# A change to a kernel

A Trainium2 kernel in Tile for eight cores. Each change is traced through the code before it is run; then its result is given, and at the end why.

## The inputs

From the reference program:

~~~python
kernel_name = 'mk_sandwich_d1_jaxref_r8_21cedd'
_drawn_inputs = setup_float32
def setup_float32(seed: int=0):
    np.random.seed(seed)
    _w = jnp.asarray
    def _L0_attn_setup():
        import jax, jax.numpy as jnp
        import numpy as np
        B, S, H_DIM = (2, 256, 256)
        N_HEADS, D_HEAD = (16, 128)
        key = jax.random.key(0)
        k1, k2, k3 = jax.random.split(key, 3)
        x = jax.random.normal(k1, (B, S, H_DIM), dtype=jnp.float32)
        w_qkv = jax.random.normal(k2, (H_DIM, 3 * N_HEADS * D_HEAD), dtype=jnp.float32) * 0.02
        w_o = jax.random.normal(k3, (N_HEADS * D_HEAD, H_DIM), dtype=jnp.float32) * 0.02
        return {'x': x, 'w_qkv': w_qkv, 'w_o': w_o}
    _L0_attn_in = _L0_attn_setup()
    def _L0_ffn_setup():
        import jax, jax.numpy as jnp
        import numpy as np
        EPS = 1e-08
        def _bit_quant(w):
            scale = jnp.maximum(jnp.mean(jnp.abs(w)), EPS)
            w_ternary = jnp.clip(jnp.round(w / scale), -1.0, 1.0)
            return w + jax.lax.stop_gradient(w_ternary - w)
        key = jax.random.key(0)
        k = jax.random.split(key, 5)
        emb, dff = (256, 1024)
        B, S = (4, 256)
        x = jax.random.normal(k[0], (B, S, emb), dtype=jnp.float32)
        w1 = jax.random.normal(k[1], (dff, emb), dtype=jnp.float32) * 0.02
        b1 = jax.random.normal(k[2], (dff,), dtype=jnp.float32) * 0.02
        w2 = jax.random.normal(k[3], (emb, dff), dtype=jnp.float32) * 0.02
        b2 = jax.random.normal(k[4], (emb,), dtype=jnp.float32) * 0.02
        return {'x': x, 'w1': w1, 'b1': b1, 'w2': w2, 'b2': b2}
    _L0_ffn_in = _L0_ffn_setup()
    _d = {'L0_attn_x': _L0_attn_in['x'], 'L0_attn_w_qkv': _L0_attn_in['w_qkv'], 'L0_attn_w_o': _L0_attn_in['w_o'], 'L0_ffn_w1': _L0_ffn_in['w1'], 'L0_ffn_b1': _L0_ffn_in['b1'], 'L0_ffn_w2': _L0_ffn_in['w2'], 'L0_ffn_b2': _L0_ffn_in['b2']}
    _x0 = _d['L0_attn_x']
    _d['L0_attn_x'] = jax.random.normal(jax.random.fold_in(jax.random.key(0), 1), (1, 2048, 256), dtype=_x0.dtype)
    del _x0
    return _d
def setup_float32(seed=0):
    import zlib
    import numpy as np
    out = dict(_drawn_inputs(seed))
    spreads = {}
    factors = {'L0_ffn_b1': 64.0, 'L0_ffn_b2': 64.0}
    for name, (base, spread) in spreads.items():
        noise = np.random.default_rng([zlib.crc32(name.encode()), seed]).standard_normal(out[name].shape)
        drawn = base * np.exp(spread * noise) if base else spread * noise
        out[name] = jnp.asarray(drawn.astype(out[name].dtype))
    for name, factor in factors.items():
        out[name] = (out[name] * factor).astype(out[name].dtype)
    return out
def setup_inputs():
    return {k: jnp.asarray(v).astype(jnp.bfloat16) for k, v in setup_float32(0).items()}
~~~

## The kernel

This version passes the check below.

~~~python
import concourse.bass as bass
import concourse.tile as tile
from concourse import mybir
from concourse.masks import make_identity
from concourse.kernels.custom_comms.mesh import (
    tile_mesh_allgather_device,
    tile_mesh_alltoall_device,
)
F32 = mybir.dt.float32
BF16 = mybir.dt.bfloat16
ACTF = mybir.ActivationFunctionType
ALU = mybir.AluOpType
AX = mybir.AxisListType
GROUPS = [list(range(8))]
EPS = 1e-5
MAGIC = 12582912.0
def input_shard_spec():
    return {}
def kernel(tc, ins, outs):
    nc = tc.nc
    x, wqkv, wo = ins["L0_attn_x"], ins["L0_attn_w_qkv"], ins["L0_attn_w_o"]
    w1, b1, w2, b2 = (ins["L0_ffn_" + k] for k in ("w1", "b1", "w2", "b2"))
    x, wqkv, wo, w1, w2 = x[:, :, :], wqkv[:, :], wo[:, :], w1[:, :], w2[:, :]
    b1, b2 = b1[:], b2[:]
    out = outs[0][:, :, :]
    SC = 1.0 / float(128) ** 0.5
    pid = nc.partition_id()
    with (
        tc.sbuf_pool(name="const", bufs=1) as cp,
        tc.sbuf_pool(name="ppool", bufs=6) as pp,
        tc.sbuf_pool(name="work", bufs=4) as wk,
        tc.psum_pool(name="ps", bufs=3) as ps,
        tc.psum_pool(name="psm", bufs=1) as psm,
    ):
        def S(shape, dt, name):
            return cp.tile(shape, dt, name=name)
        xt = S([128, 16, 256], BF16, "xt")
        xv = x.flatten().rearrange("(p t h) -> p t h", p=128, t=16)
        for c in range(4):
            nc.sync.dma_start(out=xt[:, 4 * c:4 * c + 4, :], in_=xv[:, 4 * c:4 * c + 4, :])
        wqk = S([128, 2, 2, 256], BF16, "wqk")
        wv4 = wqkv.rearrange("(kt p) (s f) -> p kt s f", p=128, s=3)
        for s in range(2):
            nc.gpsimd.dma_start(out=wqk[:, :, s, :], in_=wv4[:, :, s, bass.ds(pid * 256, 256)])
        wv = S([128, 2, 2048], BF16, "wv")
        nc.gpsimd.dma_start(out=wv[:], in_=wv4[:, :, 2, :])
        wot = S([128, 16, 256], BF16, "wot")
        nc.gpsimd.dma_start(out=wot[:], in_=wo.rearrange("(h d) n -> d h n", d=128))
        w1t = S([128, 8, 256], BF16, "w1t")
        nc.sync.dma_start(out=w1t[:], in_=w1.rearrange("(t p) d -> p t d", p=128))
        w2t = S([128, 2, 1024], BF16, "w2t")
        nc.sync.dma_start(out=w2t[:], in_=w2.rearrange("(t p) f -> p t f", p=128))
        b1t = S([1, 1024], BF16, "b1t")
        nc.sync.dma_start(out=b1t[:], in_=b1.unsqueeze(0))
        b2t = S([1, 256], BF16, "b2t")
        nc.sync.dma_start(out=b2t[:], in_=b2.unsqueeze(0))
        nc.scalar.preload_act_table_set("natural_log_exp_and_others")
        ident = S([128, 128], BF16, "ident")
        make_identity(nc, ident[:])
        ones_row = S([1, 256], BF16, "ones_row")
        nc.vector.memset(ones_row[:], 1.0)
        ones_mat = S([128, 128], F32, "ones_mat")
        nc.vector.memset(ones_mat[:], 1.0 / (1024 * 256))
        epst = S([128, 1], F32, "epst")
        nc.vector.memset(epst[:], EPS)
        def layernorm_stats(src_list, n, name):
            mv = wk.tile([128, n, 2], F32, name=name + "_mv")
            for i, s in enumerate(src_list):
                st = wk.tile([128, 6], F32, name=name + "_st")
                nc.vector.bn_stats(out=st[:], in_=s)
                nc.vector.bn_aggr(out=mv[:, i, :], in_=st[:])
            ln = wk.tile([128, n], F32, name=name + "_ln")
            nc.scalar.activation(ln[:], mv[:, :, 1], ACTF.Ln, bias=epst[:])
            rs = wk.tile([128, n], F32, name=name + "_rs")
            nc.scalar.activation(rs[:], ln[:], ACTF.Exp, scale=-0.5)
            return mv, rs
        xn = S([128, 16, 256], BF16, "xn")
        xnT = S([128, 2, 2048], BF16, "xnT")
        qT = S([128, 2, 2048], BF16, "qT")
        kT = S([128, 2, 2048], BF16, "kT")
        for c in range(4):
            mv, rs = layernorm_stats([xt[:, 4 * c + i, :] for i in range(4)], 4, "l0")
            for i in range(4):
                t = 4 * c + i
                nc.vector.tensor_scalar(
                    out=xn[:, t, :], in0=xt[:, t, :], scalar1=mv[:, i, 0:1], scalar2=rs[:, i:i + 1],
                    op0=ALU.subtract, op1=ALU.mult)
            for kt in range(2):
                tp = ps.tile([128, 512], BF16, name="tp", tag="s")
                for i in range(4):
                    nc.tensor.transpose(tp[:, 128 * i:128 * i + 128], xn[:, 4 * c + i, 128 * kt:128 * kt + 128], ident[:])
                nc.any.tensor_copy(xnT[:, kt, 512 * c:512 * c + 512], tp[:])
            for h in range(2):
                for s, dst in ((0, qT), (1, kT)):
                    pq = ps.tile([128, 512], F32, name="pq", tag="s")
                    for kt in range(2):
                        nc.tensor.matmul(pq[:], lhsT=wqk[:, kt, s, 128 * h:128 * h + 128],
                                         rhs=xnT[:, kt, 512 * c:512 * c + 512], start=kt == 0, stop=kt == 1)
                    nc.any.tensor_copy(dst[:, h, 512 * c:512 * c + 512], pq[:])
        cacc = psm.tile([128, 32], F32, name="cacc", tag="cacc")
        csend = S([128, 8, 2, 2], F32, "csend")
        first = True
        for h in range(2):
            for q in range(16):
                P = pp.tile([128, 2048], BF16, name="P")
                zp = wk.tile([128, 2], F32, name="zp")
                for half in range(2):
                    sc = ps.tile([128, 1024], F32, name="sc", tag="s")
                    for j in range(2):
                        o = 1024 * half + 512 * j
                        nc.tensor.matmul(sc[:, 512 * j:512 * j + 512], lhsT=qT[:, h, 128 * q:128 * q + 128],
                                         rhs=kT[:, h, o:o + 512], start=True, stop=True)
                    nc.scalar.activation(P[:, 1024 * half:1024 * half + 1024], sc[:], ACTF.Exp, scale=SC,
                                         accum_out=zp[:, half:half + 1])
                z = wk.tile([128, 1], F32, name="z")
                nc.vector.tensor_tensor(z[:], zp[:, 0:1], zp[:, 1:2], ALU.add)
                rz = wk.tile([128, 1], F32, name="rz")
                nc.vector.reciprocal(rz[:], z[:])
                rzb = wk.tile([128, 1], BF16, name="rzb")
                nc.vector.tensor_copy(rzb[:], rz[:])
                for t in range(16):
                    nc.tensor.matmul(cacc[:, 16 * h + t:16 * h + t + 1], lhsT=P[:, 128 * t:128 * t + 128],
                                     rhs=rzb[:], start=first, stop=q == 15, skip_group_check=True)
                    first = False
            nc.vector.tensor_copy(csend[:, :, :, h], cacc[:, 16 * h:16 * h + 16].rearrange("p (r j) -> p r j", j=2))
        xo = S([128, 2, 256], F32, "xo")
        nc.gpsimd.tensor_copy(xo[:], xt[:, bass.ds(pid * 2, 2), :])
        xoT = S([128, 2, 256], BF16, "xoT")
        nc.gpsimd.tensor_copy(xoT[:], xnT[:, :, bass.ds(pid * 256, 256)])
        vT = S([128, 16, 256], BF16, "vT")
        for h in range(0, 16, 2):
            pv = psm.tile([128, 2, 256], F32, name="pv", tag="m")
            for i in range(2):
                for kt in range(2):
                    nc.tensor.matmul(pv[:, i, :], lhsT=wv[:, kt, 128 * (h + i):128 * (h + i) + 128], rhs=xoT[:, kt, :],
                                     start=kt == 0, stop=kt == 1)
            nc.vector.tensor_copy(vT[:, h:h + 2, :], pv[:])
        Y = S([128, 2, 16, 256], BF16, "Y")
        for h in range(16):
            py = psm.tile([128, 2, 256], F32, name="py", tag="m")
            for j in range(2):
                nc.tensor.matmul(py[:, j, :], lhsT=vT[:, h, 128 * j:128 * j + 128], rhs=wot[:, h, :], start=True, stop=True)
            nc.vector.tensor_copy(Y[:, :, h, :], py[:])
        def ternary(w, sview, name):
            asum = S([128, 1], F32, name + "as")
            nc.vector.tensor_reduce(asum[:], w, AX.X, ALU.add, apply_absolute_value=True)
            pt = psm.tile([128, 1], F32, name="pt", tag="m")
            nc.tensor.matmul(pt[:], lhsT=ones_mat[:], rhs=asum[:], start=True, stop=True)
            sc_ = S([128, 1], F32, name + "sc")
            nc.vector.tensor_scalar(out=sc_[:], in0=pt[:], scalar1=1e-8, scalar2=None, op0=ALU.max)
            inv = S([128, 1], F32, name + "inv")
            nc.vector.reciprocal(inv[:], sc_[:])
            nsc = S([128, 1], F32, name + "nsc")
            nc.vector.tensor_scalar(out=nsc[:], in0=sc_[:], scalar1=-1.0, scalar2=None, op0=ALU.mult)
            cl = wk.tile([128, 2048], F32, name="cl", bufs=1)
            nc.gpsimd.tensor_scalar(out=cl[:], in0=w, scalar1=sc_[:], scalar2=nsc[:], op0=ALU.min, op1=ALU.max)
            nc.gpsimd.tensor_scalar(out=cl[:], in0=cl[:], scalar1=inv[:], scalar2=MAGIC, op0=ALU.mult, op1=ALU.add)
            tern = S([128, 2048], BF16, name + "t")
            nc.gpsimd.tensor_scalar(out=tern[:], in0=cl[:], scalar1=-MAGIC, scalar2=1.0, op0=ALU.add, op1=ALU.mult)
            return tern
        w1q = ternary(w1t[:].rearrange("p t d -> p (t d)"), None, "w1")
        w2q = ternary(w2t[:].rearrange("p t f -> p (t f)"), None, "w2")
        w1T = S([128, 2, 8, 128], BF16, "w1T")
        for kt in range(2):
            for g in range(2):
                tp = psm.tile([128, 4, 128], BF16, name="tpw", tag="m")
                for i in range(4):
                    ft = 4 * g + i
                    nc.tensor.transpose(tp[:, i, :], w1q[:, ft * 256 + kt * 128:ft * 256 + kt * 128 + 128], ident[:])
                nc.vector.tensor_copy(w1T[:, kt, 4 * g:4 * g + 4, :], tp[:])
        w2T = S([128, 8, 256], BF16, "w2T")
        for g in range(4):
            tp = psm.tile([128, 2, 2, 128], BF16, name="tpw2", tag="m")
            for i in range(2):
                for dt in range(2):
                    ft = 2 * g + i
                    nc.tensor.transpose(tp[:, i, dt, :], w2q[:, dt * 1024 + ft * 128:dt * 1024 + ft * 128 + 128], ident[:])
            nc.vector.tensor_copy(w2T[:, 2 * g:2 * g + 2, :].rearrange("p i (dt d) -> p i dt d", dt=2), tp[:])
        crecv = S([128, 8, 4], F32, "crecv")
        tile_mesh_alltoall_device(tc, crecv[:], csend[:].rearrange("p r j h -> p r (j h)"), replica_groups=GROUPS)
        x1 = S([128, 2, 256], F32, "x1")
        x2 = S([128, 2, 256], BF16, "x2")
        x2T = S([128, 2, 256], BF16, "x2T")
        po = psm.tile([128, 2, 256], F32, name="po", tag="m")
        for j in range(2):
            for h in range(16):
                dg = wk.tile([128, 128], BF16, name="dg", bufs=8)
                nc.vector.tensor_scalar(out=dg[:], in0=ident[:], scalar1=crecv[:, h // 2, 2 * j + h % 2:2 * j + h % 2 + 1],
                                        scalar2=None, op0=ALU.mult)
                nc.tensor.matmul(po[:, j, :], lhsT=dg[:], rhs=Y[:, j, h, :], start=(h == 0 and j == 0), stop=h == 15,
                                 skip_group_check=True)
        mv, rs = layernorm_stats([po[:, j, :] for j in range(2)], 2, "l1")
        for j in range(2):
            t = wk.tile([128, 256], F32, name="lt")
            nc.vector.tensor_scalar(out=t[:], in0=po[:, j, :], scalar1=mv[:, j, 0:1], scalar2=rs[:, j:j + 1],
                                    op0=ALU.subtract, op1=ALU.mult)
            nc.vector.tensor_tensor(x1[:, j, :], t[:], xo[:, j, :], ALU.add)
        mv, rs = layernorm_stats([x1[:, j, :] for j in range(2)], 2, "l2")
        for j in range(2):
            nc.vector.tensor_scalar(out=x2[:, j, :], in0=x1[:, j, :], scalar1=mv[:, j, 0:1], scalar2=rs[:, j:j + 1],
                                    op0=ALU.subtract, op1=ALU.mult)
        tp = ps.tile([128, 2, 256], BF16, name="tp2", tag="s")
        for kt in range(2):
            for j in range(2):
                nc.tensor.transpose(tp[:, kt, 128 * j:128 * j + 128], x2[:, j, 128 * kt:128 * kt + 128], ident[:])
        nc.vector.tensor_copy(x2T[:], tp[:])
        gT = S([128, 8, 256], BF16, "gT")
        for g in range(2):
            ph = ps.tile([128, 4, 256], F32, name="ph", tag="s")
            for i in range(4):
                ft = 4 * g + i
                nc.tensor.matmul(ph[:, i, :], lhsT=b1t[:, 128 * ft:128 * ft + 128], rhs=ones_row[:], start=i % 2 == 0, stop=False,
                                 skip_group_check=True)
            for i in range(4):
                ft = 4 * g + i
                for kt in range(2):
                    nc.tensor.matmul(ph[:, i, :], lhsT=w1T[:, kt, ft, :], rhs=x2T[:, kt, :], start=False, stop=kt == 1,
                                     skip_group_check=True)
            nc.scalar.activation(gT[:, 4 * g:4 * g + 4, :], ph[:], ACTF.Gelu)
        pf = psm.tile([128, 2, 256], F32, name="pf", tag="m")
        for j in range(2):
            nc.tensor.matmul(pf[:, j, :], lhsT=ones_row[:, 0:128], rhs=b2t[:], start=j == 0, stop=False, skip_group_check=True)
            for ft in range(8):
                nc.tensor.matmul(pf[:, j, :], lhsT=gT[:, ft, 128 * j:128 * j + 128], rhs=w2T[:, ft, :], start=False, stop=ft == 7,
                                 skip_group_check=True)
        mv, rs = layernorm_stats([pf[:, j, :] for j in range(2)], 2, "l3")
        res = S([128, 512], BF16, "res")
        for j in range(2):
            t = wk.tile([128, 256], F32, name="lt")
            nc.vector.tensor_scalar(out=t[:], in0=pf[:, j, :], scalar1=mv[:, j, 0:1], scalar2=rs[:, j:j + 1],
                                    op0=ALU.subtract, op1=ALU.mult)
            nc.vector.tensor_tensor(res[:, 256 * j:256 * j + 256], t[:], x1[:, j, :], ALU.add)
        every = S([128, 8, 512], BF16, "every")
        tile_mesh_allgather_device(tc, every[:], res[:], "R p f -> S p R f", replica_groups=GROUPS)
        nc.sync.dma_start(out=out.flatten().rearrange("(p f) -> p f", p=128), in_=every[:].rearrange("p r f -> p (r f)"))
~~~

## The check

Each version is built for the chip and then run in the instruction-level simulator with its race detector on. The run must end, and the outputs must be finite and agree with the reference within bounds. A version can fail by a data race, a semaphore race, a deadlock, NaN or inf, wrong values, a read of memory that it has not written, or a refusal by the build. The simulator fills memory that was never written with NaN and refuses most reads of bytes that still belong to an earlier tile. Tile gives a tile its slot at its first write; tiles of one tag take their slots in the order in which the code first writes them, while other ready work may be reordered; a deadlock over slots is found when the kernel is built.

## Change 1, to the kernel above

~~~diff
--- before.py
+++ after.py
@@ -8,14 +8,17 @@
 )
 F32 = mybir.dt.float32
 BF16 = mybir.dt.bfloat16
+I32 = mybir.dt.int32
 ACTF = mybir.ActivationFunctionType
 ALU = mybir.AluOpType
 AX = mybir.AxisListType
+ET = mybir.EngineType
 GROUPS = [list(range(8))]
 EPS = 1e-5
 MAGIC = 12582912.0
+SC = 1.0 / float(128) ** 0.5
 def input_shard_spec():
-    return {}
+    return {"L0_attn_x": (None, ("core_a", "core_b", "hbm"), None)}
 def kernel(tc, ins, outs):
     nc = tc.nc
     x, wqkv, wo = ins["L0_attn_x"], ins["L0_attn_w_qkv"], ins["L0_attn_w_o"]
@@ -23,213 +26,322 @@
     x, wqkv, wo, w1, w2 = x[:, :, :], wqkv[:, :], wo[:, :], w1[:, :], w2[:, :]
     b1, b2 = b1[:], b2[:]
     out = outs[0][:, :, :]
-    SC = 1.0 / float(128) ** 0.5
-    pid = nc.partition_id()
+    V, A, PE, G = nc.vector, nc.scalar, nc.tensor, nc.gpsimd
     with (
         tc.sbuf_pool(name="const", bufs=1) as cp,
-        tc.sbuf_pool(name="ppool", bufs=6) as pp,
+        tc.sbuf_pool(name="ppool", bufs=7) as pp,
         tc.sbuf_pool(name="work", bufs=4) as wk,
         tc.psum_pool(name="ps", bufs=3) as ps,
         tc.psum_pool(name="psm", bufs=1) as psm,
+        tc.manual_schedule(engines={ET.PE, ET.Activation, ET.DVE, ET.Pool, ET.SP}),
     ):
         def S(shape, dt, name):
             return cp.tile(shape, dt, name=name)
-        xt = S([128, 16, 256], BF16, "xt")
-        xv = x.flatten().rearrange("(p t h) -> p t h", p=128, t=16)
-        for c in range(4):
-            nc.sync.dma_start(out=xt[:, 4 * c:4 * c + 4, :], in_=xv[:, 4 * c:4 * c + 4, :])
+        pid = nc.sync.partition_id()
+        xs = S([128, 2, 256], BF16, "xs")
+        xv = x.flatten().rearrange("(p t h) -> p t h", p=128, t=2)
+        nc.sync.dma_start(out=xs[:, 0, :], in_=xv[:, 0, :])
+        nc.scalar.dma_start(out=xs[:, 1, :], in_=xv[:, 1, :])
+        A.preload_act_table_set("natural_log_exp_and_others")
         wqk = S([128, 2, 2, 256], BF16, "wqk")
         wv4 = wqkv.rearrange("(kt p) (s f) -> p kt s f", p=128, s=3)
         for s in range(2):
-            nc.gpsimd.dma_start(out=wqk[:, :, s, :], in_=wv4[:, :, s, bass.ds(pid * 256, 256)])
-        wv = S([128, 2, 2048], BF16, "wv")
-        nc.gpsimd.dma_start(out=wv[:], in_=wv4[:, :, 2, :])
+            nc.sync.dma_start(out=wqk[:, :, s, :], in_=wv4[:, :, s, bass.ds(pid * 256, 256)])
+        wv = [S([128, 2, 1024], BF16, f"wv{i}") for i in range(2)]
+        nc.sync.dma_start(out=wv[0][:], in_=wv4[:, :, 2, 0:1024])
         wot = S([128, 16, 256], BF16, "wot")
-        nc.gpsimd.dma_start(out=wot[:], in_=wo.rearrange("(h d) n -> d h n", d=128))
         w1t = S([128, 8, 256], BF16, "w1t")
-        nc.sync.dma_start(out=w1t[:], in_=w1.rearrange("(t p) d -> p t d", p=128))
         w2t = S([128, 2, 1024], BF16, "w2t")
-        nc.sync.dma_start(out=w2t[:], in_=w2.rearrange("(t p) f -> p t f", p=128))
         b1t = S([1, 1024], BF16, "b1t")
-        nc.sync.dma_start(out=b1t[:], in_=b1.unsqueeze(0))
         b2t = S([1, 256], BF16, "b2t")
-        nc.sync.dma_start(out=b2t[:], in_=b2.unsqueeze(0))
-        nc.scalar.preload_act_table_set("natural_log_exp_and_others")
         ident = S([128, 128], BF16, "ident")
         make_identity(nc, ident[:])
+        epst = S([128, 1], F32, "epst")
+        V.memset(epst[:], EPS)
         ones_row = S([1, 256], BF16, "ones_row")
-        nc.vector.memset(ones_row[:], 1.0)
+        V.memset(ones_row[:], 1.0)
         ones_mat = S([128, 128], F32, "ones_mat")
-        nc.vector.memset(ones_mat[:], 1.0 / (1024 * 256))
-        epst = S([128, 1], F32, "epst")
-        nc.vector.memset(epst[:], EPS)
-        def layernorm_stats(src_list, n, name):
-            mv = wk.tile([128, n, 2], F32, name=name + "_mv")
-            for i, s in enumerate(src_list):
-                st = wk.tile([128, 6], F32, name=name + "_st")
-                nc.vector.bn_stats(out=st[:], in_=s)
-                nc.vector.bn_aggr(out=mv[:, i, :], in_=st[:])
-            ln = wk.tile([128, n], F32, name=name + "_ln")
-            nc.scalar.activation(ln[:], mv[:, :, 1], ACTF.Ln, bias=epst[:])
-            rs = wk.tile([128, n], F32, name=name + "_rs")
-            nc.scalar.activation(rs[:], ln[:], ACTF.Exp, scale=-0.5)
-            return mv, rs
-        xn = S([128, 16, 256], BF16, "xn")
-        xnT = S([128, 2, 2048], BF16, "xnT")
+        V.memset(ones_mat[:], 1.0 / (1024 * 256))
+        def rstd(var, name):
+            ln = wk.tile([128, 1], F32, name=name + "_ln")
+            A.activation(ln[:], var, ACTF.Ln, bias=epst[:])
+            rs = wk.tile([128, 1], F32, name=name + "_rs")
+            A.activation(rs[:], ln[:], ACTF.Exp, scale=-0.5)
+            return rs
+        def stats(src, name):
+            st = wk.tile([128, 6], F32, name=name + "_st")
+            V.bn_stats(out=st[:], in_=src)
+            mv = wk.tile([128, 2], F32, name=name + "_mv")
+            V.bn_aggr(out=mv[:], in_=st[:])
+            return mv
+        xoT = S([128, 2, 2, 128], BF16, "xoT")
+        xg = [S([128, 8, 2, 128], BF16, f"xg{j}") for j in range(2)]
+        xn = S([128, 2, 256], BF16, "xn")
+        mvs = [stats(xs[:, j, :], "l0") for j in range(2)]
+        rss = [rstd(mvs[j][:, 1:2], "l0") for j in range(2)]
+        mine = [S([128, 2, 128], BF16, f"mine{j}") for j in range(2)]
+        for j in range(2):
+            V.tensor_scalar(out=xn[:, j, :], in0=xs[:, j, :], scalar1=mvs[j][:, 0:1], scalar2=rss[j][:],
+                            op0=ALU.subtract, op1=ALU.mult)
+            tp = ps.tile([128, 2, 128], BF16, name="tp", tag="s")
+            for kt in range(2):
+                PE.transpose(tp[:, kt, :], xn[:, j, 128 * kt:128 * kt + 128], ident[:])
+            V.tensor_copy(mine[j][:], tp[:])
+            A.copy(xoT[:, :, j, :], tp[:])
+            tile_mesh_allgather_device(tc, xg[j][:].rearrange("p r k f -> p r (k f)"),
+                                       mine[j][:].rearrange("p k f -> p (k f)"),
+                                       "R p f -> S p R f", replica_groups=GROUPS)
         qT = S([128, 2, 2048], BF16, "qT")
         kT = S([128, 2, 2048], BF16, "kT")
-        for c in range(4):
-            mv, rs = layernorm_stats([xt[:, 4 * c + i, :] for i in range(4)], 4, "l0")
-            for i in range(4):
-                t = 4 * c + i
-                nc.vector.tensor_scalar(
-                    out=xn[:, t, :], in0=xt[:, t, :], scalar1=mv[:, i, 0:1], scalar2=rs[:, i:i + 1],
-                    op0=ALU.subtract, op1=ALU.mult)
+        def proj(s, h, c, eng, tag):
+            dst = (qT, kT)[s]
+            pool = ps if tag == "s" else psm
+            pq = pool.tile([128, 512], F32, name="pq", tag=tag)
             for kt in range(2):
-                tp = ps.tile([128, 512], BF16, name="tp", tag="s")
-                for i in range(4):
-                    nc.tensor.transpose(tp[:, 128 * i:128 * i + 128], xn[:, 4 * c + i, 128 * kt:128 * kt + 128], ident[:])
-                nc.any.tensor_copy(xnT[:, kt, 512 * c:512 * c + 512], tp[:])
-            for h in range(2):
-                for s, dst in ((0, qT), (1, kT)):
-                    pq = ps.tile([128, 512], F32, name="pq", tag="s")
-                    for kt in range(2):
-                        nc.tensor.matmul(pq[:], lhsT=wqk[:, kt, s, 128 * h:128 * h + 128],
-                                         rhs=xnT[:, kt, 512 * c:512 * c + 512], start=kt == 0, stop=kt == 1)
-                    nc.any.tensor_copy(dst[:, h, 512 * c:512 * c + 512], pq[:])
-        cacc = psm.tile([128, 32], F32, name="cacc", tag="cacc")
-        csend = S([128, 8, 2, 2], F32, "csend")
-        first = True
-        for h in range(2):
-            for q in range(16):
-                P = pp.tile([128, 2048], BF16, name="P")
-                zp = wk.tile([128, 2], F32, name="zp")
-                for half in range(2):
-                    sc = ps.tile([128, 1024], F32, name="sc", tag="s")
-                    for j in range(2):
-                        o = 1024 * half + 512 * j
-                        nc.tensor.matmul(sc[:, 512 * j:512 * j + 512], lhsT=qT[:, h, 128 * q:128 * q + 128],
-                                         rhs=kT[:, h, o:o + 512], start=True, stop=True)
-                    nc.scalar.activation(P[:, 1024 * half:1024 * half + 1024], sc[:], ACTF.Exp, scale=SC,
-                                         accum_out=zp[:, half:half + 1])
-                z = wk.tile([128, 1], F32, name="z")
-                nc.vector.tensor_tensor(z[:], zp[:, 0:1], zp[:, 1:2], ALU.add)
-                rz = wk.tile([128, 1], F32, name="rz")
-                nc.vector.reciprocal(rz[:], z[:])
-                rzb = wk.tile([128, 1], BF16, name="rzb")
-                nc.vector.tensor_copy(rzb[:], rz[:])
-                for t in range(16):
-                    nc.tensor.matmul(cacc[:, 16 * h + t:16 * h + t + 1], lhsT=P[:, 128 * t:128 * t + 128],
-                                     rhs=rzb[:], start=first, stop=q == 15, skip_group_check=True)
-                    first = False
-            nc.vector.tensor_copy(csend[:, :, :, h], cacc[:, 16 * h:16 * h + 16].rearrange("p (r j) -> p r j", j=2))
-        xo = S([128, 2, 256], F32, "xo")
-        nc.gpsimd.tensor_copy(xo[:], xt[:, bass.ds(pid * 2, 2), :])
-        xoT = S([128, 2, 256], BF16, "xoT")
-        nc.gpsimd.tensor_copy(xoT[:], xnT[:, :, bass.ds(pid * 256, 256)])
+                PE.matmul(pq[:], lhsT=wqk[:, kt, s, 128 * h:128 * h + 128],
+                          rhs=xg[c // 2][:, 4 * (c % 2):4 * (c % 2) + 4, kt, :], start=kt == 0, stop=kt == 1)
+            d = dst[:, h, 512 * c:512 * c + 512]
+            return lambda: (A.copy(d, pq[:]) if eng == "A" else V.tensor_copy(d, pq[:]))
         vT = S([128, 16, 256], BF16, "vT")
-        for h in range(0, 16, 2):
-            pv = psm.tile([128, 2, 256], F32, name="pv", tag="m")
+        def vwork(h, eng, tag):
+            pool = ps if tag == "s" else psm
+            pv = pool.tile([128, 2, 256], F32, name="pv", tag=tag)
             for i in range(2):
+                w = wv[(h + i) // 8]
+                o = 128 * ((h + i) % 8)
                 for kt in range(2):
-                    nc.tensor.matmul(pv[:, i, :], lhsT=wv[:, kt, 128 * (h + i):128 * (h + i) + 128], rhs=xoT[:, kt, :],
-                                     start=kt == 0, stop=kt == 1)
-            nc.vector.tensor_copy(vT[:, h:h + 2, :], pv[:])
-        Y = S([128, 2, 16, 256], BF16, "Y")
-        for h in range(16):
+                    PE.matmul(pv[:, i, :], lhsT=w[:, kt, o:o + 128], rhs=xoT[:, kt, :, :],
+                              start=kt == 0, stop=kt == 1)
+            d = vT[:, h:h + 2, :]
+            return lambda: (A.copy(d, pv[:]) if eng == "A" else V.tensor_copy(d, pv[:]))
+        Y = S([128, 16, 2, 256], BF16, "Y")
+        def ywork(h):
             py = psm.tile([128, 2, 256], F32, name="py", tag="m")
             for j in range(2):
-                nc.tensor.matmul(py[:, j, :], lhsT=vT[:, h, 128 * j:128 * j + 128], rhs=wot[:, h, :], start=True, stop=True)
-            nc.vector.tensor_copy(Y[:, :, h, :], py[:])
-        def ternary(w, sview, name):
+                PE.matmul(py[:, j, :], lhsT=vT[:, h, 128 * j:128 * j + 128], rhs=wot[:, h, :], start=True, stop=True)
+            return lambda: V.tensor_copy(Y[:, h, :, :], py[:])
+        w1T = S([128, 2, 8, 128], BF16, "w1T")
+        w2T = S([128, 8, 256], BF16, "w2T")
+        w1q = S([128, 2048], BF16, "w1q")
+        w2q = S([128, 2048], BF16, "w2q")
+        def tern_scale(w, name):
             asum = S([128, 1], F32, name + "as")
-            nc.vector.tensor_reduce(asum[:], w, AX.X, ALU.add, apply_absolute_value=True)
+            V.tensor_reduce(asum[:], w, AX.X, ALU.add, apply_absolute_value=True)
             pt = psm.tile([128, 1], F32, name="pt", tag="m")
-            nc.tensor.matmul(pt[:], lhsT=ones_mat[:], rhs=asum[:], start=True, stop=True)
+            PE.matmul(pt[:], lhsT=ones_mat[:], rhs=asum[:], start=True, stop=True)
             sc_ = S([128, 1], F32, name + "sc")
-            nc.vector.tensor_scalar(out=sc_[:], in0=pt[:], scalar1=1e-8, scalar2=None, op0=ALU.max)
             inv = S([128, 1], F32, name + "inv")
-            nc.vector.reciprocal(inv[:], sc_[:])
             nsc = S([128, 1], F32, name + "nsc")
-            nc.vector.tensor_scalar(out=nsc[:], in0=sc_[:], scalar1=-1.0, scalar2=None, op0=ALU.mult)
+            def fin():
+                V.tensor_scalar(out=sc_[:], in0=pt[:], scalar1=1e-8, scalar2=None, op0=ALU.max)
+                V.reciprocal(inv[:], sc_[:])
+                V.tensor_scalar(out=nsc[:], in0=sc_[:], scalar1=-1.0, scalar2=None, op0=ALU.mult)
+            return fin, sc_, inv, nsc
+        def tern_quant(w, dst, sc_, inv, nsc):
             cl = wk.tile([128, 2048], F32, name="cl", bufs=1)
-            nc.gpsimd.tensor_scalar(out=cl[:], in0=w, scalar1=sc_[:], scalar2=nsc[:], op0=ALU.min, op1=ALU.max)
-            nc.gpsimd.tensor_scalar(out=cl[:], in0=cl[:], scalar1=inv[:], scalar2=MAGIC, op0=ALU.mult, op1=ALU.add)
-            tern = S([128, 2048], BF16, name + "t")
-            nc.gpsimd.tensor_scalar(out=tern[:], in0=cl[:], scalar1=-MAGIC, scalar2=1.0, op0=ALU.add, op1=ALU.mult)
-            return tern
-        w1q = ternary(w1t[:].rearrange("p t d -> p (t d)"), None, "w1")
-        w2q = ternary(w2t[:].rearrange("p t f -> p (t f)"), None, "w2")
-        w1T = S([128, 2, 8, 128], BF16, "w1T")
-        for kt in range(2):
-            for g in range(2):
-                tp = psm.tile([128, 4, 128], BF16, name="tpw", tag="m")
-                for i in range(4):
+            G.tensor_scalar(out=cl[:], in0=w, scalar1=sc_[:], scalar2=nsc[:], op0=ALU.min, op1=ALU.max)
+            G.tensor_scalar(out=cl[:], in0=cl[:], scalar1=inv[:], scalar2=MAGIC, op0=ALU.mult, op1=ALU.add)
+            G.tensor_scalar(out=dst[:], in0=cl[:], scalar1=-MAGIC, scalar2=1.0, op0=ALU.add, op1=ALU.mult)
+        def w1tr(kt):
+            tp = psm.tile([128, 8, 128], BF16, name="tpw", tag="m")
+            for ft in range(8):
+                PE.transpose(tp[:, ft, :], w1q[:, ft * 256 + kt * 128:ft * 256 + kt * 128 + 128], ident[:])
+            return lambda: V.tensor_copy(w1T[:, kt, :, :], tp[:])
+        def w2tr(g):
+            tp = psm.tile([128, 4, 2, 128], BF16, name="tpw2", tag="m")
+            for i in range(4):
+                for dt in range(2):
                     ft = 4 * g + i
-                    nc.tensor.transpose(tp[:, i, :], w1q[:, ft * 256 + kt * 128:ft * 256 + kt * 128 + 128], ident[:])
-                nc.vector.tensor_copy(w1T[:, kt, 4 * g:4 * g + 4, :], tp[:])
-        w2T = S([128, 8, 256], BF16, "w2T")
-        for g in range(4):
-            tp = psm.tile([128, 2, 2, 128], BF16, name="tpw2", tag="m")
-            for i in range(2):
-                for dt in range(2):
-                    ft = 2 * g + i
-                    nc.tensor.transpose(tp[:, i, dt, :], w2q[:, dt * 1024 + ft * 128:dt * 1024 + ft * 128 + 128], ident[:])
-            nc.vector.tensor_copy(w2T[:, 2 * g:2 * g + 2, :].rearrange("p i (dt d) -> p i dt d", dt=2), tp[:])
-        crecv = S([128, 8, 4], F32, "crecv")
-        tile_mesh_alltoall_device(tc, crecv[:], csend[:].rearrange("p r j h -> p r (j h)"), replica_groups=GROUPS)
+                    PE.transpose(tp[:, i, dt, :], w2q[:, dt * 1024 + ft * 128:dt * 1024 + ft * 128 + 128], ident[:])
+            return lambda: V.tensor_copy(w2T[:, 4 * g:4 * g + 4, :].rearrange("p i (dt d) -> p i dt d", dt=2), tp[:])
+        for h in range(0, 8, 2):
+            vwork(h, "A" if h % 4 else "V", "s")()
+        proj(1, 0, 0, "V", "s")()
+        proj(0, 0, 0, "A", "s")()
+        proj(1, 0, 1, "V", "s")()
+        G.tensor_copy(wv[1][0:1, 0, 0:1], xg[1][0:1, 0, 0, 0:1])
+        nc.sync.dma_start(out=wv[1][:], in_=wv4[:, :, 2, 1024:2048])
+        nc.sync.dma_start(out=wot[:], in_=wo.rearrange("(h d) n -> d h n", d=128))
+        nc.sync.dma_start(out=w1t[:], in_=w1.rearrange("(t p) d -> p t d", p=128))
+        nc.sync.dma_start(out=w2t[:], in_=w2.rearrange("(t p) f -> p t f", p=128))
+        nc.sync.dma_start(out=b1t[:], in_=b1.unsqueeze(0))
+        nc.sync.dma_start(out=b2t[:], in_=b2.unsqueeze(0))
+        cacc = psm.tile([128, 32], F32, name="cacc", tag="cacc")
+        csend = [S([128, 8, 2], F32, f"csend{h}") for h in range(2)]
+        crecv = [S([128, 8, 2], F32, f"crecv{h}") for h in range(2)]
+        sc_t, P_t, rz_t, zp_t = {}, {}, {}, {}
+        state = {"first": True}
+        def scores(s):
+            i, half = divmod(s, 2)
+            h, q = divmod(i, 16)
+            sc = ps.tile([128, 1024], F32, name="sc", tag="s")
+            for jj in range(2):
+                o = 1024 * half + 512 * jj
+                PE.matmul(sc[:, 512 * jj:512 * jj + 512], lhsT=qT[:, h, 128 * q:128 * q + 128],
+                          rhs=kT[:, h, o:o + 512], start=True, stop=True)
+            sc_t[s] = sc
+        def on_act(i):
+            return i < 2 or i % 16 >= 14 or i % 3 == 2
+        def expo(s):
+            i, half = divmod(s, 2)
+            if half == 0:
+                P_t[i] = pp.tile([128, 2048], BF16, name="P")
+                if on_act(i):
+                    zp_t[i] = wk.tile([128, 2], F32, name="zp", bufs=6)
+            kw = dict(accum_out=zp_t[i][:, half:half + 1]) if on_act(i) else {}
+            A.activation(P_t[i][:, 1024 * half:1024 * half + 1024], sc_t.pop(s)[:], ACTF.Exp, scale=SC, **kw)
+        def zwork(i):
+            z = wk.tile([128, 1], F32, name="z")
+            if on_act(i):
+                V.tensor_tensor(z[:], zp_t[i][:, 0:1], zp_t[i][:, 1:2], ALU.add)
+            else:
+                zs = wk.tile([128, 2048], BF16, name="zs", bufs=1)
+                V.tensor_scalar(out=zs[:], in0=P_t[i][:], scalar1=1.0, scalar2=0.0, op0=ALU.mult, op1=ALU.add,
+                                accum_out=z[:])
+            rzb = wk.tile([128, 1], BF16, name="rzb", bufs=6)
+            with nc.allow_low_precision("bf16 matmul operand"):
+                V.reciprocal(rzb[:], z[:])
+            rz_t[i] = rzb
+        def colsum(i):
+            h, q = divmod(i, 16)
+            P, rzb = P_t.pop(i), rz_t.pop(i)
+            for t in range(16):
+                PE.matmul(cacc[:, 16 * h + t:16 * h + t + 1], lhsT=P[:, 128 * t:128 * t + 128],
+                          rhs=rzb[:], start=state["first"], stop=q == 15, skip_group_check=True)
+                state["first"] = False
+        def send(h):
+            V.tensor_copy(csend[h][:].rearrange("p r j -> p j r"), cacc[:, 16 * h:16 * h + 16].rearrange("p (j r) -> p j r", j=2))
+            tile_mesh_alltoall_device(tc, crecv[h][:], csend[h][:], replica_groups=GROUPS)
+        hold = {}
+        def ts1():
+            fin, *hold["w1"] = tern_scale(w1t[:].rearrange("p t d -> p (t d)"), "w1")
+            return fin
+        def ts2():
+            tern_quant(w1t[:].rearrange("p t d -> p (t d)"), w1q, *hold["w1"])
+            fin, *hold["w2"] = tern_scale(w2t[:].rearrange("p t f -> p (t f)"), "w2")
+            return fin
+        def tq2():
+            tern_quant(w2t[:].rearrange("p t f -> p (t f)"), w2q, *hold["w2"])
+            return lambda: None
+        fill = []
+        fill += [(4, lambda: proj(0, 0, 1, "V", "m"))]
+        fill += [(4, lambda h=h: vwork(h, "V", "m")) for h in (8, 10)]
+        fill += [(4, lambda: proj(0, 0, 2, "V", "m"))]
+        fill += [(4, lambda h=h: vwork(h, "V", "m")) for h in (12, 14)]
+        fill += [(4, lambda: proj(0, 0, 3, "V", "m"))]
+        fill += [(4, lambda c=c: proj(1, 1, c, "V", "m")) for c in range(4)]
+        fill += [(4, lambda: proj(0, 1, 0, "V", "m"))]
+        fill += [(4, ts1), (4, ts2), (4, tq2)]
+        fill += [(4, lambda h=h: ywork(h)) for h in range(0, 5)]
+        fill += [(4, lambda c=c: proj(0, 1, c, "V", "m")) for c in (1, 2, 3)]
+        fill += [(4, lambda h=h: ywork(h)) for h in range(5, 10)]
+        fill += [(4, lambda kt=kt: w1tr(kt)) for kt in range(2)]
+        fill += [(4, lambda g=g: w2tr(g)) for g in range(2)]
+        fill += [(4, lambda h=h: ywork(h)) for h in range(10, 16)]
+        po_h = {}
+        def diagA(j):
+            if j == 0:
+                po_h["po"] = psm.tile([128, 2, 256], F32, name="po", tag="m")
+            po = po_h["po"]
+            for hh in range(8):
+                dg = wk.tile([128, 128], BF16, name="dg", bufs=8)
+                V.tensor_scalar(out=dg[:], in0=ident[:], scalar1=crecv[0][:, hh, j:j + 1], scalar2=None, op0=ALU.mult)
+                PE.matmul(po[:, j, :], lhsT=dg[:], rhs=Y[:, 2 * hh, j, :], start=(hh == 0 and j == 0), stop=False,
+                          skip_group_check=True)
+            return lambda: None
+        fill += [(56, lambda: diagA(0)), (58, lambda: diagA(1))]
+        LAG = 3
+        scores(0)
+        proj(1, 0, 2, "V", "s")()
+        proj(1, 0, 3, "A", "s")()
+        scores(1)
+        pend = None
+        for s in range(64):
+            i, half = divmod(s, 2)
+            if s + 2 < 64:
+                scores(s + 2)
+            expo(s)
+            if half == 0 and i >= LAG:
+                colsum(i - LAG)
+                if i - LAG == 15:
+                    send(0)
+            if pend is not None:
+                pend()
+                pend = None
+            if half == 0 and i >= 1:
+                zwork(i - 1)
+            if fill and s >= fill[0][0]:
+                if half == 1 or on_act(i - 1) or len(fill) > (64 - s) * 0.72:
+                    pend = fill.pop(0)[1]()
+        if pend is not None:
+            pend()
+        for f in fill:
+            f[1]()()
+        zwork(31)
+        for i in range(32 - LAG, 32):
+            colsum(i)
+        send(1)
+        po = po_h["po"]
         x1 = S([128, 2, 256], F32, "x1")
         x2 = S([128, 2, 256], BF16, "x2")
-        x2T = S([128, 2, 256], BF16, "x2T")
-        po = psm.tile([128, 2, 256], F32, name="po", tag="m")
-        for j in range(2):
-            for h in range(16):
+        ph = [ps.tile([128, 8, 128], F32, name=f"ph{j}", tag="s") for j in range(2)]
+        for j in range(2):
+            for ft in range(8):
+                PE.matmul(ph[j][:, ft, :], lhsT=b1t[:, 128 * ft:128 * ft + 128], rhs=ones_row[:, 0:128],
+                          start=ft % 4 == 0, stop=False, skip_group_check=True)
+        for j in range(2):
+            for hh in range(8):
                 dg = wk.tile([128, 128], BF16, name="dg", bufs=8)
-                nc.vector.tensor_scalar(out=dg[:], in0=ident[:], scalar1=crecv[:, h // 2, 2 * j + h % 2:2 * j + h % 2 + 1],
-                                        scalar2=None, op0=ALU.mult)
-                nc.tensor.matmul(po[:, j, :], lhsT=dg[:], rhs=Y[:, j, h, :], start=(h == 0 and j == 0), stop=h == 15,
-                                 skip_group_check=True)
-        mv, rs = layernorm_stats([po[:, j, :] for j in range(2)], 2, "l1")
-        for j in range(2):
+                c = crecv[1][:, hh, j:j + 1]
+                if j == 0 or hh < 3:
+                    V.tensor_scalar(out=dg[:], in0=ident[:], scalar1=c, scalar2=None, op0=ALU.mult)
+                else:
+                    A.activation(dg[:], ident[:], ACTF.Copy, scale=c)
+                PE.matmul(po[:, j, :], lhsT=dg[:], rhs=Y[:, 2 * hh + 1, j, :], start=False, stop=hh == 7,
+                          skip_group_check=True)
+        nmr = [None, None]
+        for j in range(2):
+            mv = stats(po[:, j, :], "l1")
+            rs = rstd(mv[:, 1:2], "l1")
+            V.scalar_tensor_tensor(out=x1[:, j, :], in0=po[:, j, :], scalar=rs[:], in1=xs[:, j, :], op0=ALU.mult, op1=ALU.add)
+            nmr[j] = wk.tile([128, 1], F32, name="nmr")
+            V.tensor_tensor(nmr[j][:], mv[:, 0:1], rs[:], ALU.mult)
+        x2T = [S([128, 2, 128], BF16, f"x2T{j}") for j in range(2)]
+        for j in range(2):
+            mv = stats(x1[:, j, :], "l2")
+            rs = rstd(mv[:, 1:2], "l2")
+            V.tensor_scalar(out=x2[:, j, :], in0=x1[:, j, :], scalar1=mv[:, 0:1], scalar2=rs[:],
+                            op0=ALU.subtract, op1=ALU.mult)
+            tp = psm.tile([128, 2, 128], BF16, name="tp2", tag="m")
+            for kt in range(2):
+                PE.transpose(tp[:, kt, :], x2[:, j, 128 * kt:128 * kt + 128], ident[:])
+            V.tensor_copy(x2T[j][:], tp[:])
+            G.tensor_scalar(out=x1[:, j, :], in0=x1[:, j, :], scalar1=nmr[j][:], scalar2=None, op0=ALU.subtract)
+        A.preload_act_table_set("gelu_and_others")
+        gT = [S([128, 8, 128], BF16, f"gT{j}") for j in range(2)]
+        for j in range(2):
+            for ft in range(8):
+                for kt in range(2):
+                    PE.matmul(ph[j][:, ft, :], lhsT=w1T[:, kt, ft, :], rhs=x2T[j][:, kt, :], start=False, stop=kt == 1,
+                              skip_group_check=True)
+            A.activation(gT[j][:], ph[j][:], ACTF.Gelu)
+        A.preload_act_table_set("natural_log_exp_and_others")
+        res = [S([128, 256], BF16, f"res{j}") for j in range(2)]
+        every = [S([128, 8, 256], BF16, f"every{j}") for j in range(2)]
+        ov = out.flatten().rearrange("(r p t h) -> t p r h", r=8, p=128, t=2)
+        pf = psm.tile([128, 2, 256], F32, name="pf", tag="cacc")
+        for j in range(2):
+            PE.matmul(pf[:, j, :], lhsT=ones_row[:, 0:128], rhs=b2t[:], start=j == 0, stop=False, skip_group_check=True)
+        for j in range(2):
+            for ft in range(8):
+                PE.matmul(pf[:, j, :], lhsT=gT[j][:, ft, :], rhs=w2T[:, ft, :], start=False, stop=ft == 7,
+                          skip_group_check=True)
+        for j in range(2):
+            mv = stats(pf[:, j, :], "l3")
+            rs = rstd(mv[:, 1:2], "l3")
             t = wk.tile([128, 256], F32, name="lt")
-            nc.vector.tensor_scalar(out=t[:], in0=po[:, j, :], scalar1=mv[:, j, 0:1], scalar2=rs[:, j:j + 1],
-                                    op0=ALU.subtract, op1=ALU.mult)
-            nc.vector.tensor_tensor(x1[:, j, :], t[:], xo[:, j, :], ALU.add)
-        mv, rs = layernorm_stats([x1[:, j, :] for j in range(2)], 2, "l2")
-        for j in range(2):
-            nc.vector.tensor_scalar(out=x2[:, j, :], in0=x1[:, j, :], scalar1=mv[:, j, 0:1], scalar2=rs[:, j:j + 1],
-                                    op0=ALU.subtract, op1=ALU.mult)
-        tp = ps.tile([128, 2, 256], BF16, name="tp2", tag="s")
-        for kt in range(2):
-            for j in range(2):
-                nc.tensor.transpose(tp[:, kt, 128 * j:128 * j + 128], x2[:, j, 128 * kt:128 * kt + 128], ident[:])
-        nc.vector.tensor_copy(x2T[:], tp[:])
-        gT = S([128, 8, 256], BF16, "gT")
-        for g in range(2):
-            ph = ps.tile([128, 4, 256], F32, name="ph", tag="s")
-            for i in range(4):
-                ft = 4 * g + i
-                nc.tensor.matmul(ph[:, i, :], lhsT=b1t[:, 128 * ft:128 * ft + 128], rhs=ones_row[:], start=i % 2 == 0, stop=False,
-                                 skip_group_check=True)
-            for i in range(4):
-                ft = 4 * g + i
-                for kt in range(2):
-                    nc.tensor.matmul(ph[:, i, :], lhsT=w1T[:, kt, ft, :], rhs=x2T[:, kt, :], start=False, stop=kt == 1,
-                                     skip_group_check=True)
-            nc.scalar.activation(gT[:, 4 * g:4 * g + 4, :], ph[:], ACTF.Gelu)
-        pf = psm.tile([128, 2, 256], F32, name="pf", tag="m")
-        for j in range(2):
-            nc.tensor.matmul(pf[:, j, :], lhsT=ones_row[:, 0:128], rhs=b2t[:], start=j == 0, stop=False, skip_group_check=True)
-            for ft in range(8):
-                nc.tensor.matmul(pf[:, j, :], lhsT=gT[:, ft, 128 * j:128 * j + 128], rhs=w2T[:, ft, :], start=False, stop=ft == 7,
-                                 skip_group_check=True)
-        mv, rs = layernorm_stats([pf[:, j, :] for j in range(2)], 2, "l3")
-        res = S([128, 512], BF16, "res")
-        for j in range(2):
-            t = wk.tile([128, 256], F32, name="lt")
-            nc.vector.tensor_scalar(out=t[:], in0=pf[:, j, :], scalar1=mv[:, j, 0:1], scalar2=rs[:, j:j + 1],
-                                    op0=ALU.subtract, op1=ALU.mult)
-            nc.vector.tensor_tensor(res[:, 256 * j:256 * j + 256], t[:], x1[:, j, :], ALU.add)
-        every = S([128, 8, 512], BF16, "every")
-        tile_mesh_allgather_device(tc, every[:], res[:], "R p f -> S p R f", replica_groups=GROUPS)
-        nc.sync.dma_start(out=out.flatten().rearrange("(p f) -> p f", p=128), in_=every[:].rearrange("p r f -> p (r f)"))
+            V.tensor_scalar(out=t[:], in0=pf[:, j, :], scalar1=mv[:, 0:1], scalar2=rs[:],
+                            op0=ALU.subtract, op1=ALU.mult)
+            V.tensor_tensor(res[j][:], t[:], x1[:, j, :], ALU.add)
+            tile_mesh_allgather_device(tc, every[j][:], res[j][:], "R p f -> S p R f", replica_groups=GROUPS)
+            nc.sync.dma_start(out=ov[j], in_=every[j][:])
~~~

### Trace

1. The diff in order.
 - Header and spec: `I32`, `ET`, a global `SC`, and `x` now sharded on dim 1.
 - Pools: `ppool` goes 6 to 7, and `tc.manual_schedule` covers five engines.
 - Loads: `xs` [128,2,256] replaces `xt`; weights move to `nc.sync`; `wv` is split in two.
 - Layer 0: local normalise and transpose, then two allgathers into `xg[j]`; `xoT` is local.
 - Work becomes closures (`proj`, `vwork`, `ywork`, `tern_*`, `w1tr`, `w2tr`) on tags `s` and `m`, some with delayed evacuation.
 - Attention: `scores`, `expo`, `zwork`, `colsum` and a `fill` list.
 - Exchange: one alltoall per head.
 - Tail: `po` in two parts, `ph`, `x2T`, `gT`, `res` and `every` per `j`, with `pf` on tag `cacc`.

2. Token order. `x.flatten().rearrange("(p t h) -> p t h", p=128, t=2)` covers 65536 = 256*256 elements, one shard. Local row is 2p+t. Output view `"(r p t h) -> t p r h"` puts rank r, partition p, half t at row 256r+2p+t. Input and output agree if shard number equals rank. The printed lines do not define the axis names in the spec, so that mapping is left open.

3. Do key columns match their owners? `proj` reads `xg[c // 2][:, 4 * (c % 2):4 * (c % 2) + 4, kt, :]`. Column 512c+k therefore holds j=c//2, rank 4(c%2)+k//128. Chunk t of 128 columns is t=8j+r: chunk 0 is j0/r0, chunk 7 is j0/r7, chunk 15 is j1/r7. `send` reads `"p (j r) -> p r j"`-equivalent data through `"p (j r) -> p j r"` into `csend[h]` viewed as p j r. Rank r receives its two columns. The old `(r j)` split was for the old token order, so the difference is required and consistent.

4. Do heads match? Core pid loads columns `pid * 256`, heads 2pid and 2pid+1. `crecv[0][:, hh, j]` meets `Y[:, 2 * hh, j, :]`, and `crecv[1]` meets `Y[:, 2 * hh + 1, j, :]`. For hh=7 these are heads 14 and 15. `Y` is [128,16,2,256], and `ywork` writes `Y[:, h, :, :]`. They match.

5. PSUM space. Tag `s` is at most 1024 fp32 = 4096 B, two banks, times 3 = 6 banks. Tags `m` and `cacc` take one bank each: `tpw` 8*128*2 = 2048 B, `tpw2` 2048 B, `pv` 2048 B. The total is 8 banks.

6. Can tag `s` deadlock? At loop s, PE runs `scores(s + 2)` before ACT runs `expo(s)`. Live tiles are s, s+1, s+2; the slot needed belonged to s-1, freed by `expo(s-1)` earlier in code. At start, `scores(0)` holds one slot while the two `proj` calls evacuate at once. For s=63 no scores are issued. No cycle.

7. Can tag `m`, one slot, deadlock through delayed copies? `pend()` runs before `fill.pop(0)` in each trip, so the previous tile's reader is emitted before the next tile's first write. For `ts1`, the `pt` reader `fin` runs at the next trip. `ts2` calls `tern_quant` with `sc_` already written by that `fin`; `tq2` likewise follows. It holds.

8. Are the `fill` results written before their readers? There are 40 items. Pops by hand: s=4 `proj(0,0,1)`, s=5 and 6 `vwork(8)` and `(10)`, s=7 `proj(0,0,2)`, s=9 and 11 `vwork(12)` and `(14)`, s=12 `proj(0,0,3)`.
 - q=4 is first read by `scores(8)` in trip 6; its copy is emitted in trip 5.
 - q=8 is read in trip 14, copied in trip 8; q=12 is read in trip 22, copied in trip 13.
 - `proj(1,1,0..3)` pop at 13, 15, 17, 18 and `proj(0,1,0)` at 19; `scores(32)` is emitted in trip 30.
 - `proj(0,1,1)` pops at 32, `(0,1,2)` at 33, `(0,1,3)` at 35; `scores(40)` comes in trip 38.
 
 All precede their readers.

9. The later items: `ts1` at 21, `ts2` at 23, `tq2` at 24, `w1tr(0)` at 43, `w2tr(1)` at 48, `ywork(15)` at 57 with its copy at 58. `diagA(0)` pops at 59 and `diagA(1)` at 60. `send(0)` is emitted at i=18, trip 36, so `crecv[0]` has a writer earlier in the code. `po` takes `m` only after every other `m` user, and `tp2` first writes after both reads of `po`. Closed.

10. Softmax pipeline. `zwork(i-1)` at trip 2i precedes `colsum(i-1)` at trip 2(i+2). `P` has at most four or five live against 7 slots; `rzb` has three against 6. The end runs `zwork(31)` and colsums 29 to 31, so all 32 are summed. Where `on_act(i)` is false, `zp_t[i]` is neither made nor read; z comes from `accum_out=z[:]` with multiply by 1 and add 0, a plain row sum into fp32. Whether the builder forms that sum with `op1` is not printed; add is right under either reading.

11. Accumulation bits. The Trainium skill's page on PSUM says a first matmul clears the bits of the whole bank and later unflagged writes overwrite where clear.
 - `cacc`: one `start`, each column first overwritten, then added.
 - `po`: start only at hh=0, j=0; j=1 finds clear bits; head-odd terms add.
 - `ph[j]`: two banks, `ft % 4 == 0` starts each one; the w1 terms add on the bias.
 - `pf`: start at j=0 only, before either j accumulates.
 
 No group loses a partial sum.

12. Is x1 wrong because the mean is omitted? `scalar_tensor_tensor` gives po*rs + xs. The omitted mean*rs is constant along the row, which the l2 normalisation removes. GpSimd then subtracts `nmr[j]` in place, after the Vector reads in code, before the final add of `x1`. Correct.

13. Operands. `scalar_tensor_tensor` has one PSUM tensor input, which that page allows. GpSimd touches only `x1`, `nmr`, `wv`, `xg`, weights and `cl`, all SBUF. `reciprocal` to bf16 sits in `allow_low_precision`. `A.activation(dg[:], ident[:], ACTF.Copy, scale=c)` takes a [128,1] scale; the Trainium skill's page on ScalarE allows pointer scales and places copy in every table set. Matmul `rhs` of [128,4,128] against an output of [128,512] has equal free counts; that the builder flattens them is not printed.

14. The odd line `G.tensor_copy(wv[1][0:1, 0, 0:1], xg[1]...)` looks like corrupting weights. The following DMA rewrites all of `wv[1]`, and Tile orders that write after the copy. `vwork(8)` reads after it. It only delays loads until the gather lands.

15. `tp` is read by `V.tensor_copy` and `A.copy` in one bank. Tile orders same-bank pairs of two engines within a tensor, so no collision follows. SBUF shrinks in `xt`, `xn`, `xnT` and grows, among others, by one P slot, `zs` and `xg`; the sum is around 165 KiB, below 208 KiB.

16. Collectives now run six times instead of twice, with the same program order on each core and separate destination tiles. Their semaphores lie in helpers whose lines are left out.

17. Weighing: no fault is found. The riskiest new access is the read of `qT` by `scores(8)` against the deferred copy, closed by `pend()` in trip 5. Remaining doubt lies in shard order, repeated helpers and builder acceptance. The forecast is a pass.

Verdict before the run: it passes the check (chance of passing: 77 in 100).

### Result

The version passed the check.

## Why change 1 passed

A near version read memory that it had not written, or went out of bounds:

~~~text
concourse.bass_interp.WorkerFailure: Worker process crashed during simulation: 1 (exit code 1), 2 (exit code 1), 3 (exit code 1), 4 (exit code 1), 5 (exit code 1), 6 (exit code 1), 7 (exit code 1), 8 (exit code 1)
Worker 1 raised RuntimeError: Attempt to read data for sbuf tensor qT_186 (id: 33) accessed memory that's uninitialized
(The other workers' errors are in this exception's `raised`, and on stderr.)
~~~

From that version to this one:

~~~diff
--- before.py
+++ after.py
@@ -225,15 +225,15 @@
             return lambda: None
         fill = []
-        fill += [(4, lambda c=c: proj(0, 0, c, "V", "m")) for c in (1,)]
-        fill += [(4, lambda h=h: vwork(h, "V", "m")) for h in (8, 10, 12, 14)]
-        fill += [(4, lambda c=c: proj(0, 0, c, "V", "m")) for c in (2,)]
-        fill += [(4, lambda h=h: ywork(h)) for h in range(0, 3)]
-        fill += [(4, lambda c=c: proj(0, 0, c, "V", "m")) for c in (3,)]
+        fill += [(4, lambda: proj(0, 0, 1, "V", "m"))]
+        fill += [(4, lambda h=h: vwork(h, "V", "m")) for h in (8, 10)]
+        fill += [(4, lambda: proj(0, 0, 2, "V", "m"))]
+        fill += [(4, lambda h=h: vwork(h, "V", "m")) for h in (12, 14)]
+        fill += [(4, lambda: proj(0, 0, 3, "V", "m"))]
+        fill += [(4, lambda c=c: proj(1, 1, c, "V", "m")) for c in range(4)]
+        fill += [(4, lambda: proj(0, 1, 0, "V", "m"))]
         fill += [(4, ts1), (4, ts2), (4, tq2)]
-        for c in range(4):
-            fill += [(4, lambda c=c: proj(1, 1, c, "V", "m"))]
-        fill += [(4, lambda: proj(0, 1, 0, "V", "m"))]
-        fill += [(4, lambda h=h: ywork(h)) for h in range(3, 10)]
+        fill += [(4, lambda h=h: ywork(h)) for h in range(0, 5)]
         fill += [(4, lambda c=c: proj(0, 1, c, "V", "m")) for c in (1, 2, 3)]
+        fill += [(4, lambda h=h: ywork(h)) for h in range(5, 10)]
         fill += [(4, lambda kt=kt: w1tr(kt)) for kt in range(2)]
         fill += [(4, lambda g=g: w2tr(g)) for g in range(2)]
~~~

The easiest place to break is a Q projection emitted too late. `proj` returns its copy into `qT`, and the loop emits that copy only at `pend()` one trip after the pop, behind that trip's `scores(s + 2)`. Tile finds what a read must wait for in the accesses traced before it, so a write emitted later does not hold the read back and emission order decides the case.

Both versions have 40 `fill` items and pop on the same trips. Here `proj(0, 1, 0, "V", "m")` pops at trip 19 and its copy follows in trip 20, before `scores(32)` in trip 30. The loop over `c in (1, 2, 3)` pops at 32, 33 and 35; its first copy, in trip 33, precedes `scores(40)` in trip 38.

In the near version the ternary items and three `ywork` items came earlier. `proj(0, 1, 0, ...)` popped at 29, so its copy was emitted in trip 30 behind `scores(32)`, which reads `qT[:, 1, 0:128]`. By emission order that is the first read of `qT` that comes ahead of its write, and it fits "qT_186 ... uninitialized"; the message names the tensor and not the instruction. `proj(0, 1, 1, ...)` popped at 39, also after `scores(40)`. The tightest case here is `scores(8)` in trip 6, with its copy in trip 5.

The trace in hindsight. The forecast was right. Step 8 decided it: its pop trips recount correctly, and it tests head 1 (`scores(32)`, `scores(40)`), where the near version breaks.

Step 9, "both reads of `po`": there are four, two for each `j`, and all are emitted before `tp2`. Step 10, "at most four or five live": `expo` makes tile i before `colsum(i - LAG)`, so in emission order at most 4 of 7 are live. Step 13, "GpSimd touches only": in the printed `G` calls it also reads `sc_`, `nsc` and `inv` and writes `w1q` and `w2q`, all SBUF; `make_identity` and the collective helpers are not counted here.

Steps 2, 13 and 16 left shard order, the matmul's operand shapes and the helpers' semaphores to unprinted lines. The pass settles these for the simulator; the chip was not run.

To carry over. When deferred work is reordered in a hand-scheduled loop, compute the trip on which each write is actually emitted, including a copy delayed by one trip and its place inside that trip. Compare it with the trip of the first prefetched read, for every head and block.
